# A change to a kernel

A Trainium2 kernel in raw Bass. Each change is traced through the code before it is run; then its result is given, and at the end why.

## The inputs

From the reference program:

~~~python
kernel_name = 'mk_dlrm_tower_d1_rec_r8_b9d384'
~~~

The reference program's inputs, by name, type and shape:

~~~text
dense_ctx: float32 [2048, 16]
ids: int32 [2048, 32]
tbl_0: float32 [1250, 256]
tbl_1: float32 [12500, 256]
tbl_2: float32 [1000, 256]
tbl_3: float32 [1250, 256]
tbl_4: float32 [1000, 256]
tbl_5: float32 [1000, 256]
tbl_6: float32 [1000, 256]
tbl_7: float32 [1250, 256]
tbl_8: float32 [1000, 256]
tbl_9: float32 [1000, 256]
tbl_10: float32 [1250, 256]
tbl_11: float32 [1250, 256]
tbl_12: float32 [12500, 256]
tbl_13: float32 [12500, 256]
tbl_14: float32 [1000, 256]
tbl_15: float32 [12500, 256]
tbl_16: float32 [12500, 256]
tbl_17: float32 [1250, 256]
tbl_18: float32 [1000, 256]
tbl_19: float32 [12500, 256]
tbl_20: float32 [1250, 256]
tbl_21: float32 [12500, 256]
tbl_22: float32 [12500, 256]
tbl_23: float32 [1250, 256]
tbl_24: float32 [1000, 256]
tbl_25: float32 [1250, 256]
tbl_26: float32 [1000, 256]
tbl_27: float32 [1000, 256]
tbl_28: float32 [1250, 256]
tbl_29: float32 [1000, 256]
tbl_30: float32 [1000, 256]
tbl_31: float32 [1250, 256]
W_top1: float32 [512, 512]
b_top1: float32 [512]
W_top2: float32 [512, 256]
b_top2: float32 [256]
W_top3: float32 [256, 1]
~~~

## The kernel

This version passes the check below. Lines that stand in the diff are not repeated here, as marked.

~~~python
from contextlib import ExitStack
import numpy as np
import concourse.bass as bass
import concourse.mybir as mybir
FIELDS = 32
D = 256
P = 128
BATCH = 2048
CONTEXT = 16
HALF = FIELDS // 2
PAIRS = FIELDS * (FIELDS - 1) // 2
CYCLIC = FIELDS * (HALF - 1)
# ... lines 13 to 21 stand in the diff
def pair_order():
    upper = np.zeros((FIELDS, FIELDS), np.int64)
    rows, cols = np.triu_indices(FIELDS, k=1)
    upper[rows, cols] = upper[cols, rows] = np.arange(PAIRS)
    upper = upper[np.ix_(SLOTS, SLOTS)]
    order = [upper[i, (i + k) % FIELDS] for i in range(FIELDS) for k in range(1, HALF)]
    order += [upper[i, i + HALF] for i in range(HALF)]
    order += list(range(PAIRS, PAIRS + CONTEXT))
    return np.array(order)
def dlrm_tower(nc, dense_ctx, ids, small_ids, tables, w1, b1, w2, b2, w3, out):
    fp32 = mybir.dt.float32
    fp32r = mybir.dt.float32r
    int32 = mybir.dt.int32
    ALU = mybir.AluOpType
    ACT = mybir.ActivationFunctionType
    CHUNKS = D // P
    QUADS = P // FIELDS
    GROUPS = P // QUADS
    FEATURES = PAIRS + CONTEXT
    COLS = FIELDS - 1
    KC = FEATURES // P
    M1 = HIDDEN1 // P
    ZROW = FIELDS + HALF
# ... lines 45 to 84 stand in the diff
            return ctx.enter_context(nc.sbuf_tensor(name, shape, dt))
        def psum(name, shape):
            return ctx.enter_context(nc.psum_tensor(name, shape, fp32))
# ... lines 88 to 101 stand in the diff
        w2_sb = sbuf("w2_sb", [P, M1, HIDDEN2])
        w3_sb = sbuf("w3_sb", [P, HIDDEN2])
        b1_sb = sbuf("b1_sb", [P, M1])
        b2_sb = sbuf("b2_sb", [P, HIDDEN2])
        ident = sbuf("ident", [P, P])
# ... lines 107 to 120 stand in the diff
                 w1_sb[0:SP, :, :].rearrange("p k n -> p (k n)").rearrange("p (r d) -> p r d", r=SUB)]
        square = products[:, 0:COLS * ZROW].rearrange("p (i j) -> p i j", j=ZROW)
        diagonal = products[:, :].rearrange("p (i k) -> p i k", k=ZROW + 1)
        row_ids_in = [sem(f"row_ids_in{i}") for i in range(2)]
        ids_across_in = [sem(f"ids_across_in{i}") for i in range(IDS_RING)]
        dense_in = sem("dense_in")
# ... lines 127 to 143 stand in the diff
        gram_done = sem("gram_done")
        unfolded = sem("unfolded")
        wrapped = sem("wrapped")
        picked = sem("picked")
        ft_done = sem("ft_done")
        ft_kept = sem("ft_kept")
        h1_done = sem("h1_done")
        last_h1_done = sem("last_h1_done")
        h1_kept = sem("h1_kept")
        h2_done = sem("h2_done")
        h2_kept = sem("h2_kept")
        y_done = sem("y_done")
        y_turned = sem("y_turned")
        y_kept = sem("y_kept")
# ... lines 158 to 182 stand in the diff
                    sp.wait_ge(low_ready, i - STAGES + 1)
                table = tables[i].rearrange("(p r) d -> p r d", r=SUB)
                sp.dma_start(stage[i % STAGES][0:SP_WIDE, :, :], table[0:SP_WIDE, :, :],
                             ).then_inc(stage_in[i % STAGES], 16)
                sp.dma_start(stage[i % STAGES][SP_WIDE:SP, :, :], table[SP_WIDE:SP, :, :],
                             ).then_inc(stage_in[i % STAGES], 16)
            def load_dense(t):
                if t > 0:
                    sp.wait_ge(ft_done, t)
                sp.dma_start(features[:, PAIRS:FEATURES], dense_ctx[t * P:(t + 1) * P, :]).then_inc(dense_in, 16)
            sp.dma_start(row_ids[:, 0, :], ids[:, 0, :]).then_inc(row_ids_in[0], 16)
            load_ids(0)
            load_table(0)
            load_table(1)
            sp.dma_start(row_ids[:, 1:TILES, :], ids[:, 1:TILES, :]).then_inc(row_ids_in[1], 16)
            for n in range(1, IDS_RING):
# ... lines 199 to 239 stand in the diff
                               base=0, pattern=[[-1, P]], channel_multiplier=1).then_inc(ident_ready, 1)
            pool.iota(row_numbers[:, :], pattern=[[1, SUB]], base=0,
                      channel_multiplier=SUB).then_inc(row_numbers_ready, 1)
            for n in range(len(UNITS)):
                gather(n)
# ... lines 245 to 284 stand in the diff
                    at = g % BANK_GROUPS * COLS
                    for c in range(CHUNKS):
                        for q in range(QUADS):
                            s = q * FIELDS + g
                            last = pe.matmul(gram_ps[q * FIELDS:(q + 1) * FIELDS, g // BANK_GROUPS, at:at + COLS],
                                             turned[:, c, s, :], turned[:, c, s, 0:COLS],
                                             start=(c == 0), stop=(c == CHUNKS - 1))
                if portion == PARTS - 1:
                    last.then_inc(gram_done, 1)
            def turn_features(t):
                pe.wait_ge(picked, t * PICKS + 1)
                if t > 0:
                    pe.wait_ge(y_done, t)
                for c in range(KC):
                    if c == KC - 1:
                        pe.wait_ge(picked, (t + 1) * PICKS)
                        pe.wait_ge(dense_in, (t + 1) * 16)
                    last = pe.transpose(top_ps[:, c * P:(c + 1) * P], features[:, c * P:(c + 1) * P], ident[:, :])
                last.then_inc(ft_done, 1)
            def layer1(t, m):
                if m == 0:
                    pe.wait_ge(ft_kept, t + 1)
                    if t == 0:
                        pe.wait_ge(weights_in, 16 * LOADED)
                bank = last_h1[m] if t == TILES - 1 else top_ps
                for c in range(KC):
                    last = pe.matmul(bank[:, m * P:(m + 1) * P], w1_sb[:, c, m * P:(m + 1) * P],
                                     features_t[:, c, :], start=(c == 0), stop=(c == KC - 1))
                if t == TILES - 1:
                    last.then_inc(last_h1_done, 1)
                elif m == M1 - 1:
                    last.then_inc(h1_done, 1)
            def layer2(t):
                if t < TILES - 1:
                    pe.wait_ge(h1_kept, (t + 1) * M1)
                for c in range(M1):
                    if t == TILES - 1:
                        pe.wait_ge(h1_kept, t * M1 + c + 1)
                    last = pe.matmul((last_h2 if t == TILES - 1 else top_ps)[:, 0:HIDDEN2], hidden1[:, c, :],
                                     w2_sb[:, c, :], start=(c == 0), stop=(c == M1 - 1))
                last.then_inc(h2_done, 1)
            def keep_running(times):
# ... lines 327 to 364 stand in the diff
            layer2(TILES - 1)
            pe.wait_ge(y_done, TILES)
            pe.transpose(top_ps[0:TILES, 0:P], y_sb[:, :], ident[:, :]).then_inc(y_turned, 1)
# ... lines 368 to 395 stand in the diff
                               square[:, FIELDS - HALF + 1:COLS, 0:HALF], ACT.Copy).then_inc(wrapped, 1)
                act.wait_ge(wrapped, t + 1)
                if t > 0:
                    act.wait_ge(ft_done, t)
                else:
                    act.wait_ge(low_ready, SMALL)
                cyclic = features[:, 0:CYCLIC].rearrange("p (i k) -> p i k", i=FIELDS)
                act.activation(cyclic[:, 0:COLS, :], diagonal[:, 0:COLS, 1:HALF], ACT.Copy).then_inc(picked, 1)
                act.activation(cyclic[:, COLS, :], square[:, 0:HALF - 1, COLS], ACT.Copy).then_inc(picked, 1)
                act.activation(features[:, CYCLIC:PAIRS], diagonal[:, 0:HALF, HALF], ACT.Copy).then_inc(picked, 1)
            def keep_features(t):
                act.wait_ge(ft_done, t + 1)
                if t > 0:
                    act.wait_ge(h1_done, t)
                act.activation(features_t, top_ps[:, :].rearrange("p (k s) -> p k s", k=KC),
                               ACT.Copy).then_inc(ft_kept, 1)
            def keep_hidden1(t):
                if t < TILES - 1:
                    act.wait_ge(h1_done, t + 1)
                if t == 0:
                    act.wait_ge(weights_in, 16 * LOADED)
                else:
                    act.wait_ge(h2_done, t)
                for m in range(M1):
                    if t == TILES - 1:
                        act.wait_ge(last_h1_done, m + 1)
# ... lines 422 to 472 stand in the diff
            act.wait_ge(y_turned, 1)
            act.activation(y_rows, top_ps[0:TILES, 0:P], ACT.Copy).then_inc(y_kept, 1)
# ... lines 475 to 488 stand in the diff
                    dve.wait_ge(picked, t * PICKS)
                grams = gram_ps[:, :, 0:BANK_GROUPS * COLS].rearrange("p b (g j) -> p j b g", j=COLS)
                dve.transpose(square[:, 0:COLS, 0:FIELDS], grams).then_inc(unfolded, 1)
            def last_layers(t):
                dve.wait_ge(h2_done, t + 1)
                if t == 0:
                    dve.wait_ge(weights_in, 16 * LOADED)
                else:
                    dve.wait_ge(y_done, t)
                bank = last_h2 if t == TILES - 1 else top_ps
                biased = bank[:, HIDDEN2:2 * HIDDEN2]
                dve.tensor_tensor(biased, bank[:, 0:HIDDEN2], b2_sb[:, :], ALU.add).then_inc(h2_kept, 1)
                dve.wait_ge(h2_kept, t + 1)
                dve.scalar_tensor_tensor(out=weighted, in0=biased, scalar=0.0, in1=w3_sb[:, :],
                                         op0=ALU.max, op1=ALU.mult, accum_out=y_sb[:, t:t + 1]).then_inc(y_done, 1)
            def split_low(i):
# ... lines 505 to 525 stand in the diff
def kernel(**inputs):
    import concourse.bacc as bacc
    from concourse.bass_utils import run_bass_kernel_spmd
    nc = bacc.Bacc("TRN2", target_bir_lowering=False, num_devices=1)
    laid = {name: np.ascontiguousarray(a) for name, a in inputs.items()}
    laid["W_top1"] = np.ascontiguousarray(laid["W_top1"][pair_order()])
    by_slot = laid["ids"][:, SLOTS]
    laid["small_ids"] = np.ascontiguousarray(by_slot[:, :SMALL].T)
    laid["ids"] = np.ascontiguousarray(by_slot.reshape(TILES, P, FIELDS).transpose(1, 0, 2))
    laid["b_top1"] = np.ascontiguousarray(laid["b_top1"].reshape(-1, P).T)
    arrays, aps = {}, {}
    for name, a in laid.items():
        arrays[f"in_{name}"] = a
        aps[name] = nc.dram_tensor(f"in_{name}", a.shape, mybir.dt.from_np(a.dtype), kind="ExternalInput").ap()
    out = nc.dram_tensor("out_y", (BATCH, 1), mybir.dt.float32, kind="ExternalOutput").ap()
    dlrm_tower(nc, aps["dense_ctx"], aps["ids"], aps["small_ids"], [aps[f"tbl_{f}"] for f in SLOTS],
               aps["W_top1"], aps["b_top1"], aps["W_top2"], aps["b_top2"], aps["W_top3"], out)
    r = run_bass_kernel_spmd(nc, [arrays], core_ids=[0])
    return r.results[0]["out_y"]
~~~

## The check

Each version is built for the chip and then run in the instruction-level simulator with its race detector on. The run must end, and the outputs must be finite and agree with the reference within bounds. A version can fail by a data race, a semaphore race, a deadlock, NaN or inf, wrong values, a read of memory that it has not written, or a refusal by the build. The simulator fills memory that was never written with NaN and refuses most reads of bytes that still belong to an earlier tile.

## Change 1, to the kernel above

~~~diff
--- before.py
+++ after.py
@@ -13,9 +13,7 @@
 HIDDEN1 = 512
 HIDDEN2 = 256
 SMALL_ROWS = 1000
-EVEN_FIELDS = [2, 4, 5]
-ODD_FIELDS = [6, 8, 9]
-SMALL_FIELDS = EVEN_FIELDS + ODD_FIELDS
+SMALL_FIELDS = [2, 4, 5, 6, 8, 9, 14]
 SMALL = len(SMALL_FIELDS)
 SLOTS = SMALL_FIELDS + [f for f in range(FIELDS) if f not in SMALL_FIELDS]
 TILES = BATCH // P
@@ -45,40 +43,30 @@
     SUB = 8
     SP = SMALL_ROWS // SUB
     SP_WIDE = SP // 16 * 16
-    EVENS = len(EVEN_FIELDS)
-    PAIRED = [list(range(f, min(f + 2, FIELDS))) for f in range(SMALL, FIELDS, 2)]
-    ODD_PAIRED = [list(range(f, min(f + 2, SMALL))) for f in range(EVENS, SMALL, 2)]
-    UNITS = [(0, unit) for unit in PAIRED + ODD_PAIRED]
-    BEGIN = [0, len(UNITS)]
-    for later in range(1, TILES):
-        UNITS += [(later, unit) for unit in PAIRED]
-        BEGIN.append(len(UNITS))
-    PLACES = 9
-    ACT_UNITS = [0, 2, 6, 9, 12]
-    RING = 4
-    LOOK_AFTER = [3, 7, 11]
-    SPLIT_AFTER = [1, 4, 7, 10, 13]
-    EARLY_AFTER = [3, 4, 5, 6]
-    TURN_FEATURES_AFTER = 6
-    LAYER1_AFTER = 9
+    LOOKED = [3, 5] + [SMALL] * (TILES - 2)
+    U = FIELDS // 2
+    HOMES = (SMALL + 1) // 2
+    PLACES = 8
+    ORDER_FIRST = [4, 5, 6, 7, 2, 3] + list(range(8, U)) + [1, 0]
+    ORDER = [4, 5, 6, 0, 1, 7, 2, 3] + list(range(8, U))
+    UNITS = [(tile, u) for tile in range(TILES) for u in (ORDER if tile else ORDER_FIRST)]
+    ACT_UNITS = [0, 1, 4, 6, 8, 10, 12, 14]
+    RING = 3
+    LOOK_AFTER = [4, 8, 12]
+    SPLIT_AFTER = [1, 4, 7, 10, 13, 15]
+    EARLY_AFTER = [4, 5, 6]
+    TURN_FEATURES_AFTER = 7
+    LAYER1_AFTER = 10
     PARTS = 8
     GPP = GROUPS // PARTS
     BANK_GROUPS = GROUPS // 2
     STAGES = 2
-    IDS_RING = 3
-    OUTS = 4 * CHUNKS
-    LOOKUPS, FIRST = [], {}
-    for step in range(-1, TILES):
-        FIRST[step] = len(LOOKUPS)
-        n = step + 1
-        if step == -1:
-            LOOKUPS += [(f, 0, 2) for f in range(EVENS)]
-        elif n < TILES and n % 2 == 0:
-            LOOKUPS += [(f, n, 2) for f in range(EVENS)]
-        elif n < TILES:
-            LOOKUPS += [(f, n, min(2, TILES - n)) for f in range(EVENS, SMALL)]
-    FIRST[TILES] = len(LOOKUPS)
-    PRODUCTS = CHUNKS * SUB * 2
+    IDS_RING = 4
+    HOTS = 12
+    LOOKUPS, FIRST = [], [0]
+    for tile in range(TILES):
+        LOOKUPS += [(tile, f) for f in range(LOOKED[tile])]
+        FIRST.append(len(LOOKUPS))
     ctx = ExitStack()
     with ctx:
         def sbuf(name, shape, dt=fp32):
@@ -88,14 +76,14 @@
         def sem(name):
             return ctx.enter_context(nc.semaphore(name))
         row_ids = sbuf("row_ids", [P, TILES, FIELDS], int32)
-        ids_across = sbuf("ids_across", [P, IDS_RING, 2 * P], int32)
+        ids_across = sbuf("ids_across", [P, IDS_RING, P], int32)
         row_numbers = sbuf("row_numbers", [SP, SUB], int32)
-        minus_rows = sbuf("minus_rows", [SP, SUB])
-        one_hot = [sbuf(f"one_hot{i}", [SP, SUB, 2 * P], fp32r) for i in range(2)]
+        sub_row = sbuf("sub_row", [SP, SUB])
+        one_hot = sbuf("one_hot", [SP, HOTS, P], fp32r)
         small = sbuf("small", [SP, SMALL, SUB, 2, D], fp32r)
+        home_rows = sbuf("home_rows", [P, HOMES, 2, D])
         rows = sbuf("rows", [P, PLACES, 2, D])
         turned = sbuf("turned", [P, CHUNKS, P, FIELDS])
-        ahead = sbuf("ahead", [P, SMALL, CHUNKS, 2 * P])
         products = sbuf("products", [P, COLS * (ZROW + 1)])
         area = sbuf("area", [P, SUB * D])
         w1_sb = sbuf("w1_sb", [P, KC, HIDDEN1])
@@ -107,14 +95,14 @@
         y_sb = sbuf("y_sb", [P, TILES])
         gram_ps = psum("gram_ps", [P, 2, 512])
         turn_ps = [psum(f"turn_ps{i}", [P, 512]) for i in range(RING)]
-        look_ps = psum("look_ps", [P, 512])
+        look_ps = [psum(f"look_ps{i}", [P, 2, D]) for i in range(2)]
         top_ps = psum("top_ps", [P, KC * P])
         features = area[:, 0:FEATURES]
         features_t = area[:, FEATURES:2 * FEATURES].rearrange("p (k s) -> p k s", k=KC)
         hidden1 = area[:, 2 * FEATURES:3 * FEATURES].rearrange("p (m s) -> p m s", m=M1)
-        last_h1 = [top_ps, look_ps, turn_ps[0], turn_ps[1]]
-        last_h2 = turn_ps[2]
-        spare_ps = turn_ps[3]
+        last_h1 = [top_ps, turn_ps[0], turn_ps[1], turn_ps[2]]
+        last_h2 = look_ps[0].rearrange("p k d -> p (k d)")
+        spare_ps = look_ps[1].rearrange("p k d -> p (k d)")
         weighted = area[:, 3 * FEATURES:3 * FEATURES + HIDDEN2]
         y_rows = area[0:TILES, 0:P]
         stage = [area[0:SP, :].rearrange("p (r d) -> p r d", r=SUB),
@@ -127,17 +115,17 @@
         weights_in = sem("weights_in")
         stage_in = [sem(f"stage_in{i}") for i in range(STAGES)]
         gathered = [sem(f"gathered{i}") for i in range(PLACES)]
+        home_gathered = [sem(f"home_gathered{i}") for i in range(2 * HOMES)]
         row_numbers_ready = sem("row_numbers_ready")
         ident_zero = sem("ident_zero")
         ident_ready = sem("ident_ready")
-        minus_rows_ready = sem("minus_rows_ready")
-        distance_made = sem("distance_made")
+        sub_row_ready = sem("sub_row_ready")
         high_ready = sem("high_ready")
         low_ready = sem("low_ready")
         one_hot_made = sem("one_hot_made")
+        one_hot_used = sem("one_hot_used")
+        high_kept = sem("high_kept")
         looked_up = sem("looked_up")
-        look_kept = sem("look_kept")
-        placed = sem("placed")
         turn_done = sem("turn_done")
         act_kept = sem("act_kept")
         dve_kept = sem("dve_kept")
@@ -158,25 +146,40 @@
         y_out = sem("y_out")
         PICKS = 3
         LOADED = KC + 4
+        def looked(t, f):
+            return f < LOOKED[t]
         def by_act(n):
-            return n - BEGIN[UNITS[n][0]] in ACT_UNITS
+            return n % U in ACT_UNITS
         def n_act_kept(n):
             return sum(by_act(m) for m in range(n + 1))
         def n_dve_kept(n):
             return sum(not by_act(m) for m in range(n + 1))
+        def in_ring(n):
+            return sum(u >= HOMES for _, u in UNITS[:n + 1])
+        def place_of(n):
+            return (in_ring(n) - 1) % PLACES
         def n_gathered(n):
-            return 16 * sum(len(UNITS[m][1]) for m in range(n % PLACES, n + 1, PLACES))
+            return 32 * ((in_ring(n) - 1) // PLACES + 1)
+        def last_in_place(n):
+            t, u = UNITS[n]
+            if u < HOMES:
+                return UNITS.index((t - 1, u)) if t > 0 else None
+            if in_ring(n) <= PLACES:
+                return None
+            return next(m for m in range(n) if UNITS[m][1] >= HOMES and in_ring(m) == in_ring(n) - PLACES)
+        def row_of(n, j):
+            u = UNITS[n][1]
+            return home_rows[:, u, j, :] if u < HOMES else rows[:, place_of(n), j, :]
         def n_ids(n):
             return 16 * (n // IDS_RING + 1)
         block = ctx.enter_context(nc.Block())
         @block.sync
         def _(sp):
             def load_ids(n):
-                f, t, tiles = LOOKUPS[n]
+                t, f = LOOKUPS[n]
                 if n >= IDS_RING:
-                    sp.wait_ge(one_hot_made, n - IDS_RING + 1)
-                sp.dma_start(ids_across[:, n % IDS_RING, 0:tiles * P],
-                             small_ids[f, t * P:(t + tiles) * P].partition_broadcast(P),
+                    sp.wait_ge(one_hot_made, (n - IDS_RING + 1) * SUB)
+                sp.dma_start(ids_across[:, n % IDS_RING, :], small_ids[f, t * P:(t + 1) * P].partition_broadcast(P),
                              ).then_inc(ids_across_in[n % IDS_RING], 16)
             def load_table(i):
                 if i >= STAGES:
@@ -199,41 +202,44 @@
                 load_ids(n)
             load_table(2)
             load_table(3)
-            load_ids(3)
+            load_ids(4)
             load_table(4)
+            load_ids(5)
             load_table(5)
-            load_ids(4)
+            load_ids(6)
+            load_table(6)
             sp.dma_start(w2_sb[:, :, :], w2.rearrange("(k p) n -> p k n", p=P)).then_inc(weights_in, 16)
             sp.dma_start(w3_sb[:, :], w3.rearrange("n a -> (a n)").partition_broadcast(P)).then_inc(weights_in, 16)
             sp.dma_start(b1_sb[:, :], b1).then_inc(weights_in, 16)
             sp.dma_start(b2_sb[:, :], b2.partition_broadcast(P)).then_inc(weights_in, 16)
-            load_ids(5)
             sp.wait_ge(low_ready, SMALL)
             load_dense(0)
             for c in range(KC):
                 sp.dma_start(w1_sb[:, c, :], w1[c * P:(c + 1) * P, :]).then_inc(weights_in, 16)
-            for t in range(TILES):
-                if t + 2 in FIRST:
+            for n in range(FIRST[1] + IDS_RING, FIRST[2]):
+                load_ids(n)
+            for t in range(1, TILES):
+                load_dense(t)
+                if t + 1 < TILES:
                     for n in range(FIRST[t + 1], FIRST[t + 2]):
                         load_ids(n)
-                if t + 1 < TILES:
-                    load_dense(t + 1)
             sp.wait_ge(y_kept, 1)
             sp.dma_start(out.rearrange("(t p) a -> t (p a)", p=P), y_rows).then_inc(y_out, 16)
             sp.wait_ge(y_out, 16)
         @block.gpsimd
         def _(pool):
             def gather(n):
-                t, unit = UNITS[n]
-                if n == 0 or n == BEGIN[1]:
+                t, u = UNITS[n]
+                fields = [f for f in (2 * u, 2 * u + 1) if not looked(t, f)]
+                if n == 0 or n == U:
                     pool.wait_ge(row_ids_in[t], 16)
-                if n >= PLACES:
-                    pool.wait_ge(turn_done, n - PLACES + 1)
-                for j, f in enumerate(unit):
+                if fields and last_in_place(n) is not None:
+                    pool.wait_ge(turn_done, last_in_place(n) + 1)
+                for f in fields:
                     pool.indirect_dma_start(
-                        out=rows[:, n % PLACES, j, :], out_offset=None, in_=tables[f],
+                        out=row_of(n, f % 2), out_offset=None, in_=tables[f],
                         in_offset=bass.IndirectOffsetOnAxis(ap=row_ids[:, t, f:f + 1], axis=0),
-                    ).then_inc(gathered[n % PLACES], 16)
+                    ).then_inc(home_gathered[f] if u < HOMES else gathered[place_of(n)], 16)
             pool.memset(ident[:, :], 0.0).then_inc(ident_zero, 1)
             pool.wait_ge(ident_zero, 1)
             pool.affine_select(out=ident[:, :], in_=ident[:, :], compare_op=ALU.not_equal, fill=1.0,
@@ -245,40 +251,41 @@
         @block.tensor
         def _(pe):
             def turn(n):
-                _, unit = UNITS[n]
-                pe.wait_ge(gathered[n % PLACES], n_gathered(n))
+                t, u = UNITS[n]
+                if u >= HOMES:
+                    pe.wait_ge(gathered[place_of(n)], n_gathered(n))
+                else:
+                    for f in (2 * u, 2 * u + 1):
+                        if looked(t, f):
+                            pe.wait_ge(looked_up, FIRST[t] + f + 1)
+                        else:
+                            pe.wait_ge(home_gathered[f], 16 * sum(not looked(m, f) for m in range(t + 1)))
                 if n >= RING:
                     if by_act(n - RING):
                         pe.wait_ge(act_kept, n_act_kept(n - RING))
                     else:
                         pe.wait_ge(dve_kept, n_dve_kept(n - RING))
                 for c in range(CHUNKS):
-                    for j in range(len(unit)):
-                        at = (c * len(unit) + j) * P
-                        last = pe.transpose(turn_ps[n % RING][:, at:at + P],
-                                            rows[:, n % PLACES, j, c * P:(c + 1) * P], ident[:, :])
+                    for j in range(2):
+                        at = (c * 2 + j) * P
+                        last = pe.transpose(turn_ps[n % RING][:, at:at + P], row_of(n, j)[:, c * P:(c + 1) * P],
+                                            ident[:, :])
                 last.then_inc(turn_done, 1)
-            def look_up(n, first, end):
-                f, _, tiles = LOOKUPS[n]
-                width = tiles * P
-                if first == 0:
-                    pe.wait_ge(one_hot_made, n + 1)
-                    if n < SMALL:
+            def look_up(n, subrows):
+                _, f = LOOKUPS[n]
+                for r in subrows:
+                    if r == 0 and n < FIRST[3]:
                         pe.wait_ge(low_ready, f + 1)
-                    if n > 0:
-                        pe.wait_ge(look_kept, n)
-                for k in range(first, end):
-                    c, r, part = k // (2 * SUB), k // 2 % SUB, k % 2
-                    last = pe.matmul(look_ps[:, c * width:(c + 1) * width],
-                                     small[:, f, r, part, c * P:(c + 1) * P], one_hot[n % 2][:, r, 0:width],
-                                     start=(r == 0 and part == 0), stop=(r == SUB - 1 and part == 1))
-                if end == PRODUCTS:
-                    last.then_inc(looked_up, 1)
+                    if r == 0 and n >= 2:
+                        pe.wait_ge(looked_up, n - 1)
+                    pe.wait_ge(one_hot_made, n * SUB + r + 1)
+                    pe.matmul(look_ps[n % 2][:, :, :].rearrange("p k d -> p (k d)"), one_hot[:, (n * SUB + r) % HOTS, :],
+                              small[:, f, r, :, :].rearrange("p k d -> p (k d)"),
+                              start=(r == 0), stop=(r == SUB - 1)).then_inc(one_hot_used, 1)
             def gram(t, portion):
                 if portion == 0:
-                    pe.wait_ge(act_kept, n_act_kept(BEGIN[t + 1] - 1))
-                    pe.wait_ge(dve_kept, n_dve_kept(BEGIN[t + 1] - 1))
-                    pe.wait_ge(placed, 2 * t + 1)
+                    pe.wait_ge(act_kept, n_act_kept((t + 1) * U - 1))
+                    pe.wait_ge(dve_kept, n_dve_kept((t + 1) * U - 1))
                     if t > 0:
                         pe.wait_ge(unfolded, t)
                 for g in range(portion * GPP, (portion + 1) * GPP):
@@ -327,38 +334,37 @@
                 for _ in range(times):
                     pe.matmul(spare_ps[:, :], ident[:, :], w1_sb[:, 0, :], start=True, stop=True)
             def turn_all(t):
-                for i in range(len(EARLY_AFTER), BEGIN[t + 1] - BEGIN[t]):
-                    turn(BEGIN[t] + i)
+                for i in range(len(EARLY_AFTER), U):
+                    turn(t * U + i)
                     if i == TURN_FEATURES_AFTER:
                         turn_features(t - 1)
                     if LAYER1_AFTER <= i < LAYER1_AFTER + M1:
                         layer1(t - 1, i - LAYER1_AFTER)
             def look_between(t, k):
-                made = FIRST[t + 1] - FIRST[t]
-                for n in range(made):
-                    begin, end = (n * (PARTS + 1) + made - 1) // made, ((n + 1) * (PARTS + 1) + made - 1) // made
-                    if begin <= k < end:
-                        look_up(FIRST[t] + n, PRODUCTS * (k - begin) // (end - begin),
-                                PRODUCTS * (k + 1 - begin) // (end - begin))
+                made = (FIRST[t + 1] - FIRST[t]) * SUB
+                for at in range(made * k // (PARTS + 1), made * (k + 1) // (PARTS + 1)):
+                    look_up(FIRST[t] + at // SUB, [at % SUB])
             pe.wait_ge(ident_ready, 1)
-            for i in range(BEGIN[1]):
+            for i in range(U):
                 turn(i)
                 if i in LOOK_AFTER:
-                    look_up(LOOK_AFTER.index(i), 0, PRODUCTS)
+                    look_up(LOOK_AFTER.index(i), range(SUB))
             for t in range(TILES):
                 if t > 0:
                     turn_all(t)
                 for k in range(PARTS):
-                    look_between(t, k)
+                    if t + 1 < TILES:
+                        look_between(t + 1, k)
                     gram(t, k)
                     if t > 0 and k == 0:
                         layer2(t - 1)
                     if k in EARLY_AFTER and t + 1 < TILES:
-                        turn(BEGIN[t + 1] + EARLY_AFTER.index(k))
+                        turn((t + 1) * U + EARLY_AFTER.index(k))
                     if t == TILES - 1 and k > 0:
                         keep_running(1)
-                look_between(t, PARTS)
-            keep_running(3)
+                if t + 1 < TILES:
+                    look_between(t + 1, PARTS)
+            keep_running(2)
             turn_features(TILES - 1)
             for m in range(M1):
                 layer1(TILES - 1, m)
@@ -368,28 +374,19 @@
         @block.scalar
         def _(act):
             def keep_turned(n):
-                t, unit = UNITS[n]
+                t, u = UNITS[n]
                 act.wait_ge(turn_done, n + 1)
                 if t > 0:
                     act.wait_ge(gram_done, t)
-                f = unit[0]
-                act.activation(turned[:, :, :, f:f + len(unit)],
-                               turn_ps[n % RING][:, 0:CHUNKS * len(unit) * P].rearrange(
-                                   "p (c f s) -> p c s f", c=CHUNKS, f=len(unit)), ACT.Copy).then_inc(act_kept, 1)
-            def keep_looked_up(n):
-                f, _, tiles = LOOKUPS[n]
-                act.wait_ge(looked_up, n + 1)
-                act.activation(ahead[:, f, :, 0:tiles * P],
-                               look_ps[:, 0:CHUNKS * tiles * P].rearrange("p (c s) -> p c s", c=CHUNKS),
-                               ACT.Copy).then_inc(look_kept, 1)
-            def place(t):
-                act.wait_ge(look_kept, FIRST[t])
-                if t > 0:
-                    act.wait_ge(gram_done, t)
-                both = [(slice(0, EVENS), t % 2), (slice(EVENS, SMALL), 1 - t % 2)]
-                for fs, half in both if t > 0 else both[:1]:
-                    act.activation(turned[:, :, :, fs].rearrange("p c s f -> p f c s"),
-                                   ahead[:, fs, :, half * P:(half + 1) * P], ACT.Copy).then_inc(placed, 1)
+                act.activation(turned[:, :, :, 2 * u:2 * u + 2],
+                               turn_ps[n % RING][:, :].rearrange("p (c f s) -> p c s f", c=CHUNKS, f=2),
+                               ACT.Copy).then_inc(act_kept, 1)
+            def keep_high(n):
+                t, f = LOOKUPS[n]
+                act.wait_ge(one_hot_used, (n + 1) * SUB)
+                if t > 0:
+                    act.wait_ge(turn_done, UNITS.index((t - 1, f // 2)) + 1)
+                act.activation(home_rows[:, f // 2, f % 2, :], look_ps[n % 2][:, 0, :], ACT.Copy).then_inc(high_kept, 1)
             def pick(t):
                 act.wait_ge(unfolded, t + 1)
                 act.activation(square[:, FIELDS - HALF + 1:COLS, FIELDS:ZROW],
@@ -422,51 +419,30 @@
                     bank = last_h1[m] if t == TILES - 1 else top_ps
                     act.activation(hidden1[:, m, :], bank[:, m * P:(m + 1) * P], ACT.Relu,
                                    bias=b1_sb[:, m:m + 1]).then_inc(h1_kept, 1)
-            def make_one_hot(n):
-                _, _, tiles = LOOKUPS[n]
-                width = tiles * P
-                act.wait_ge(ids_across_in[n % IDS_RING], n_ids(n))
-                if n >= 2:
-                    act.wait_ge(looked_up, n - 1)
-                for r in range(SUB):
-                    act.activation(one_hot[n % 2][:, r, 0:width], ids_across[0:SP, n % IDS_RING, 0:width], ACT.Abs,
-                                   bias=minus_rows[:, r:r + 1]).then_inc(distance_made, 1)
-                act.wait_ge(distance_made, (n + 1) * SUB)
-                act.activation(one_hot[n % 2][:, :, 0:width], one_hot[n % 2][:, :, 0:width], ACT.Relu,
-                               bias=1.0, scale=-1.0).then_inc(one_hot_made, 1)
             def split_high(i):
                 act.wait_ge(stage_in[i % STAGES], 32 * (i // STAGES + 1))
                 act.activation(small[:, i, :, 0, :], stage[i % STAGES], ACT.Copy).then_inc(high_ready, 1)
             split_high(0)
-            act.wait_ge(minus_rows_ready, 1)
-            make_one_hot(0)
-            for i in range(BEGIN[1]):
+            for i in range(U):
                 if i in ACT_UNITS:
                     keep_turned(i)
                 if i in SPLIT_AFTER:
                     split_high(SPLIT_AFTER.index(i) + 1)
                 if i in LOOK_AFTER:
-                    make_one_hot(LOOK_AFTER.index(i) + 1)
-                    keep_looked_up(LOOK_AFTER.index(i))
-            place(0)
-            for t in range(TILES):
-                if t > 0:
-                    for i in ACT_UNITS[:2]:
-                        keep_turned(BEGIN[t] + i)
-                    if FIRST[t] > FIRST[t - 1]:
-                        keep_looked_up(FIRST[t] - 1)
-                    pick(t - 1)
-                    keep_turned(BEGIN[t] + ACT_UNITS[2])
-                    keep_features(t - 1)
-                    place(t)
-                    for i in ACT_UNITS[3:]:
-                        keep_turned(BEGIN[t] + i)
-                    keep_hidden1(t - 1)
-                for n in range(FIRST[t], FIRST[t + 1]):
-                    if n + 1 < len(LOOKUPS):
-                        make_one_hot(n + 1)
-                    if n < FIRST[t + 1] - 1:
-                        keep_looked_up(n)
+                    keep_high(LOOK_AFTER.index(i))
+            for t in range(1, TILES):
+                for n in range(FIRST[t], FIRST[t + 1] - 1):
+                    keep_high(n)
+                for i in ACT_UNITS[:2]:
+                    keep_turned(t * U + i)
+                keep_high(FIRST[t + 1] - 1)
+                pick(t - 1)
+                for i in ACT_UNITS[2:4]:
+                    keep_turned(t * U + i)
+                keep_features(t - 1)
+                for i in ACT_UNITS[4:]:
+                    keep_turned(t * U + i)
+                keep_hidden1(t - 1)
             pick(TILES - 1)
             keep_features(TILES - 1)
             keep_hidden1(TILES - 1)
@@ -475,14 +451,13 @@
         @block.vector
         def _(dve):
             def keep_turned(n):
-                t, unit = UNITS[n]
+                t, u = UNITS[n]
                 dve.wait_ge(turn_done, n + 1)
                 if t > 0:
                     dve.wait_ge(gram_done, t)
-                f = unit[0]
-                dve.tensor_copy(turned[:, :, :, f:f + len(unit)],
-                                turn_ps[n % RING][:, 0:CHUNKS * len(unit) * P].rearrange(
-                                    "p (c f s) -> p c s f", c=CHUNKS, f=len(unit))).then_inc(dve_kept, 1)
+                dve.tensor_copy(turned[:, :, :, 2 * u:2 * u + 2],
+                                turn_ps[n % RING][:, :].rearrange("p (c f s) -> p c s f", c=CHUNKS, f=2),
+                                ).then_inc(dve_kept, 1)
             def unfold(t):
                 dve.wait_ge(gram_done, t + 1)
                 if t > 0:
@@ -505,21 +480,58 @@
                 dve.wait_ge(high_ready, i + 1)
                 dve.tensor_tensor(small[:, i, :, 1, :], stage[i % STAGES], small[:, i, :, 0, :],
                                   ALU.subtract).then_inc(low_ready, 1)
+            def make_one_hot(n, subrows):
+                if n >= len(LOOKUPS):
+                    return
+                dve.wait_ge(ids_across_in[n % IDS_RING], n_ids(n))
+                for r in subrows:
+                    at = n * SUB + r
+                    if at >= HOTS:
+                        dve.wait_ge(one_hot_used, at - HOTS + 1)
+                    dve.tensor_scalar(one_hot[:, at % HOTS, :], ids_across[0:SP, n % IDS_RING, :],
+                                      sub_row[:, r:r + 1], None, ALU.is_equal).then_inc(one_hot_made, 1)
+            def add_parts(n):
+                _, f = LOOKUPS[n]
+                home = home_rows[:, f // 2, f % 2, :]
+                dve.wait_ge(high_kept, n + 1)
+                dve.tensor_tensor(home, look_ps[n % 2][:, 1, :], home, ALU.add).then_inc(looked_up, 1)
+            early, late = range(HOTS - SUB), range(HOTS - SUB, SUB)
             dve.wait_ge(row_numbers_ready, 1)
-            dve.tensor_scalar(minus_rows[:, :], row_numbers[:, :], -1.0, None, ALU.mult).then_inc(minus_rows_ready, 1)
+            dve.tensor_copy(sub_row[:, :], row_numbers[:, :]).then_inc(sub_row_ready, 1)
+            dve.wait_ge(sub_row_ready, 1)
+            make_one_hot(0, range(SUB))
+            make_one_hot(1, early)
             split_low(0)
-            for i in range(BEGIN[1]):
+            for i in range(U):
                 if i not in ACT_UNITS:
                     keep_turned(i)
                 if i in SPLIT_AFTER:
                     split_low(SPLIT_AFTER.index(i) + 1)
+                if i in LOOK_AFTER:
+                    n = LOOK_AFTER.index(i)
+                    make_one_hot(n + 1, late)
+                    make_one_hot(n + 2, early)
+                    add_parts(n)
             for t in range(TILES):
                 if t > 0:
                     unfold(t - 1)
-                    for n in range(BEGIN[t], BEGIN[t + 1]):
-                        if not by_act(n):
-                            keep_turned(n)
-                if t > 0:
+                    mine = [t * U + i for i in range(U) if i not in ACT_UNITS]
+                    for n in mine[:2]:
+                        keep_turned(n)
+                    add_parts(FIRST[t + 1] - 1)
+                    for n in mine[2:]:
+                        keep_turned(n)
+                    make_one_hot(FIRST[t + 1], late)
+                    make_one_hot(FIRST[t + 1] + 1, early)
+                if t + 1 < TILES:
+                    for n in range(FIRST[t + 1], FIRST[t + 2] - 1):
+                        make_one_hot(n + 1, late)
+                        if n < FIRST[t + 2] - 2:
+                            make_one_hot(n + 2, early)
+                        add_parts(n)
+                        if t > 0 and n == FIRST[t + 1]:
+                            last_layers(t - 1)
+                else:
                     last_layers(t - 1)
             unfold(TILES - 1)
             last_layers(TILES - 1)
~~~

### Trace

1. Hunks in order.
 - Constants: SMALL_FIELDS becomes seven fields, so SMALL=7.
 - Schedule: LOOKED=[3,5,7,...], U=16, HOMES=4, PLACES=8, RING=3, IDS_RING=4, HOTS=12, and a new LOOKUPS/FIRST.
 - SBUF: ids_across narrows, sub_row replaces minus_rows, one_hot becomes 12 slots of [SP, P], home_rows is added, ahead goes.
 - PSUM: turn_ps has 3 banks, look_ps has 2; last_h1, last_h2 and spare_ps are re-aliased.
 - Semaphores: home_gathered, one_hot_used, high_kept and sub_row_ready come; minus_rows_ready, distance_made, look_kept and placed go.
 - SP: load order and the load_ids wait. Pool: gathers into home_rows or rows.
 - PE: turn, look_up and gram waits. ACT: keep_high replaces make_one_hot, keep_looked_up and place.
 - DVE: make_one_hot in early/late halves, add_parts, and a new main loop.

2. Space. Old bytes per partition: 2048+3072+64+16384+98304+18432+32768+12288 plus the unchanged 29196 (products 6076, area 8192, w1 8192, w2 4096, w3 1024, b1 16, b2 1024, ident 512, y_sb 64) = 212556. New: 2048+2048+64+6144+114688+8192+16384+32768+29196 = 211532. The Trainium skill's SBUF page gives about 208 KiB usable = 212992, and the new sum is below the old one. PSUM: gram 2 + turn 3 + look 2 + top 1 = 8 banks. Both fit.

3. Operands. The look-up matmul has stationary one_hot [125,128] and moving small [125,512], both fp32r, into one 2 KiB bank; the PSUM page of the Trainium skill sets one bank as the limit, met exactly. add_parts reads one PSUM input and one SBUF input. sub_row[p,r]=8p+r matches the table view "(p r)". `tensor_scalar(... is_equal)` compares integers below 1000, exact in fp32.

4. Gathers. Do home rows lose their waits? For t>0, keep_high waits `turn_done` of (t-1, f//2), and Pool waits `last_in_place(n) + 1`. Field 3 is gathered in tile 0 only; PE waits home_gathered[3] at 16 before that turn, so ACT's tile-1 write follows the DMA through turn_done. Field 7 counts 16, 32, 48 on its own semaphore. Ring places use 32 per trip, with reuse gated by turn_done. Closed.

5. PSUM look banks. PE reuses bank n%2 after `pe.wait_ge(looked_up, n - 1)`, that is after add_parts(n-2), which itself waits on high_kept. ACT and DVE reads of a bank are ordered by high_kept. keep_running writes look_ps[1] only in tile 15, after the home turns waited for all look-ups. Closed.

6. First trips of make_one_hot: early=range(4), late=range(4,8). Before the unit loop: lookup 0 whole (made 8), 1 early (12). At i=4: 1 late (16), 2 early (20). At i=8: 2 late, 3 early (28). At i=12: 3 late, 4 early (36). Slot reuse at 12 waits one_hot_used 1, fed by look_up(0). SP's load_ids(4) waits 8, load_ids(5) 16, load_ids(6) 24; each is met before the DVE step that needs those ids or the table behind them. Tile 0 proceeds.

7. Trip t=0 of the DVE loop: FIRST=[0,3,8,15,...], n runs 3..6.
 - n=3: 4 late, 5 early (44).
 - n=4: 5 late, 6 early (52).
 - n=5: 6 late, 7 early (60).
 - n=6: 7 late (64). `if n < FIRST[t + 2] - 2` is 6<6, so 8 early is skipped.

 Who makes sub-rows 0..3 of lookup 8?

8. Trip t=1: after keep_turned, `make_one_hot(FIRST[t + 1], late)` is make_one_hot(8, late), at=68..71, then `make_one_hot(FIRST[t + 1] + 1, early)`, at=72..75. No printed line makes at=64..67. The counter therefore reads 68 after 8 late and 72 after 9 early, four fewer than the positions assume.

9. Does PE hang at lookup 8? It waits 65..72, which are reached. Its r=0..3 read slots 64..67 mod 12 = 4..7, which still hold at=52..55, the one-hots of lookup 6. Those are finite but the wrong rows. Is the read racing? The next writer of slot 4 is at=76, which waits one_hot_used 65, so it is ordered. The values of lookup 8 are wrong, yet the run goes on.

10. Rest of t=1, n=8..13. n=8: 9 late (76), 10 early (80); lookup 9 waits 73..80, met. n=9: 84, then 88; lookup 10 waits 81..88, met. The deficit of four is covered each time by the next early half. n=12: 13 late, 14 early (112); lookup 13 waits 105..112, met. n=13: 14 late (116), and 13<13 is false, so no early half follows. SP's load_ids(14) waits 88, reached. DVE finishes t=1 with one_hot_made=116.

11. Lookup 14 is the last one for tile 2. Its r=4 is at=116 and needs `one_hot_made` 117. Where is it on PE? look_between(2,k) has made=56; k=8 covers 56*8//9=49 to 56, and r=4 is index 52, so it sits in the closing `look_between(t + 1, PARTS)` of t=1, after gram(1,7) and before turn_all(2). PE stops there unless DVE adds one more.

12. Can DVE add one? At t=2 it runs unfold(1), whose gram_done 2 is available, then `for n in mine[:2]`: i=2 and 3, units 34 and 35. Unit 34 was turned early after k=6. Unit 35 waits turn_done 36, and turn(35) is the first turn of turn_all(2), behind the blocked look_up. add_parts(14) and make_one_hot(15, late) come later still in DVE's order. Could ACT free it? one_hot_made is incremented by DVE alone. PE waits on DVE and DVE waits on PE.

13. Weighing. Lookup 8's stale one-hots would give wrong values, but the run cannot reach the output: in tile 1, PE waits for 117 with 116 made, while DVE waits for a turn PE has not issued. This follows from counts alone, on every schedule. No earlier race was found. The forecast is a hang.

Verdict before the run: it deadlocks (chance of passing: 3 in 100).

### Result

The version deadlocked.

~~~text
DeadlockException: Deadlock detected!
simulate(): machine quiescent with 13 timeline(s) still parked — deadlock:
  Core 0: PE waits for DVE, DVE waits for PE.
  Core 0: PE is stuck at I-2778 (Matmult, kernel.py:282): one_hot_made (Sem132) is 116 and must be >= 117. DVE I-11144 (TensorScalarPtr, kernel.py:491) would add 1, but comes 16 instructions after I-11120, where DVE is stuck; 675 more instructions would add to it.
  Core 0: DVE is stuck at I-11120 (EventSemaphore, just before kernel.py:458): turn_done (Sem136) is 35 and must be >= 36. PE I-2791 (Matmult, kernel.py:271) would add 1, but comes 8 instructions after I-2778, where PE is stuck; 220 more instructions would add to it.
  Core 0: SP is stuck at I-112 (DMACopy, kernel.py:195): ft_done (Sem143) is 1 and must be >= 2. PE I-2826 (Matmult, kernel.py:309) would add 1, but comes 34 instructions after I-2778, where PE is stuck; 14 more instructions would add to it.
  Core 0: PL is stuck at I-603 (RegisterMove, just before kernel.py:239): turn_done (Sem136) is 35 and must be >= 38. PE I-2791 (Matmult, kernel.py:271) would add 1, but comes 8 instructions after I-2778, where PE is stuck; 220 more instructions would add to it.
  Core 
~~~

## Trying a fix

Steps 7, 8 and 11 found it: the skipped early half of lookup 8 leaves `one_hot_made` at 116 under PE's 117, and DVE's `turn_done` stays 35 under 36. The same slip recurs at each later tile's first lookup. The repair supplies all eight sub-rows there.

~~~diff
--- before.py
+++ after.py
@@ -522,5 +522,5 @@
                     for n in mine[2:]:
                         keep_turned(n)
-                    make_one_hot(FIRST[t + 1], late)
+                    make_one_hot(FIRST[t + 1], range(SUB))
                     make_one_hot(FIRST[t + 1] + 1, early)
                 if t + 1 < TILES:
~~~

Lookup 8 now makes at=64..71, so 9 early ends at 76 and 14 late at 120. at=75 needs `one_hot_used` 64, already given by lookup 7. Dropping the `if` instead would make DVE wait for ids 8 before `unfold(0)`, while `load_dense(1)` holds SP for `ft_done` 1, a new cycle. No buffer grows. The last tile returns early through `len(LOOKUPS)`. The remaining risk is a later fault that the hang hid. Chance of passing: 90 in 100.

The patched version passed the check.

The patched version passed, so the added sub-rows end the cycle of waits and no hidden fault showed; it was not run on a chip. The patch cures the fault, since slots and counter follow the positions again. It gives up no overlap that the change had: those four sub-rows were never made. A separate `make_one_hot(FIRST[t + 1], early)` just before the old line would serve equally, though untested.

## Why change 1 failed

The deciding rule comes from the code: a wait on a count needs that many increments that can be made while the waiting engine stands still. In `make_one_hot` the count also stands for the position, so a skipped half shifts every later wait and leaves stale slots.

Before the change each call of `make_one_hot(n)` built a whole lookup and added 1 to `one_hot_made`, so no half could be lost at a tile boundary.

On a chip (not run) the same cycle of waits would hang; the Trainium skill's page on debugging hangs lists unsatisfiable semaphore waits as a usual cause.

The trace in hindsight. The forecast of a hang was right, and by the real cause. Steps 7 and 8 decided it, and steps 11 and 12 closed the cycle; their counts are those of the message. The second fault, stale one-hots for lookup 8 in step 9, follows from the code, though the run does not show it by value; the patched version does not have it, since the same line writes positions 64 to 67. The result settles that the build accepted the space and operands of steps 2 and 3.

To carry over. When a producer is split into early and late halves across loop trips, count each half at the boundary where a guard skips one, and compare the running semaphore total with the position the consumer waits for.
